# A change to a kernel

A Trainium2 kernel in raw Bass. Each change is traced through the code before it is run; then its result is given, and at the end why.

## The kernel

This version passes the check below. Parts that the changes do not touch are left out, as marked.

~~~python
from contextlib import ExitStack
import concourse.bass as bass
from concourse import mybir
F32 = mybir.dt.float32
BF16 = mybir.dt.bfloat16
ACT = mybir.ActivationFunctionType
ALU = mybir.AluOpType
AX = mybir.AxisListType
P = 128
B, S, D = 2, 1024, 256
T = B * S
KD = D // P
CH = 512
NCH = T // CH
# ... lines 15 to 31 left out
        self.core, self.stack = core, ExitStack()
# ... lines 33 to 40 left out
        core = self.core
# ... lines 42 to 45 left out
        for sem in self.sems:
            core.nc.gpsimd.sem_clear(sem)
        core.cleared += self.sems
    def sb(self, name, shape, dt=F32):
        return self.stack.enter_context(self.core.nc.sbuf_tensor(self.tag + name, shape, dt))
    def psum(self, name, shape, dt=F32):
        return self.stack.enter_context(self.core.nc.psum_tensor(self.tag + name, shape, dt))
    def sem(self, name):
        self.sems.append(self.core.nc.alloc_semaphore(self.tag + name))
        return self.sems[-1]
# ... lines 56 to 87 left out
def norm(core, consts, src, dst, center, weight=None, bias=None, add_to=None, prefetch=()):
    with core.scope() as s:
# ... lines 90 to 131 left out
        def _(dve):
            if center:
                for c in range(NCH):
                    dve.wait_ge(mean_ready, c + 1)
                    cs = slice(c * CH, (c + 1) * CH)
                    dve.tensor_tensor(dst[:, :, cs], src[:, :, cs],
                                      psum[:, c, :].unsqueeze(1).to_broadcast([P, KD, CH]),
                                      ALU.subtract).then_inc(centered, 1)
# ... lines 140 to 173 left out
UNITS = EB * NS
# ... lines 175 to 180 left out
def mixers(core, consts, xn, res, x, runs, post, source=None):
# ... lines 182 to 186 left out
    with core.scope() as s:
# ... lines 188 to 197 left out
        first = runs[0][0]
# ... lines 199 to 243 left out
        for kind, count in (("x", EB), ("conv", EB), ("rows", 1), ("dt", EB)):
# ... lines 245 to 273 left out
        def _(sp):
# ... lines 275 to 277 left out
            def store_rows(g):
                w = tile["rows", g, 0]
                sp.wait_ge(work_free[w % 2], w // 2 + 1)
                sp.dma_start(rows_d[g % 2], xd[BC0:XD, :]).then_inc(stored, 16)
                sp.wait_ge(stored, 16 * (g + 1))
# ... lines 283 to 288 left out
            sp.dma_start(w_in[:, :, 0:EI], dram[f"{first}_in"][:, :, 0:EI]).then_inc(in_x_loaded, 16)
            sp.dma_start(taps[:], dram[f"{first}_taps"]).then_inc(taps_loaded, 16)
# ... lines 291 to 293 left out
            sp.dma_start(w_x[:], dram[f"{first}_x"]).then_inc(x_loaded, 16)
            sp.dma_start(w_dt[:], dram[f"{first}_dt"]).then_inc(dt_loaded, 16)
            sp.dma_start(w_in[:, :, EI:2 * EI], dram[f"{first}_in"][:, :, EI:2 * EI]).then_inc(in_z_loaded, 16)
            sp.dma_start(w_out[:], dram[f"{first}_out"]).then_inc(out_loaded, 16)
# ... lines 298 to 461 left out
        def _(dve):
            def scan(g, i):
                unit = g * UNITS + i
                begin = 0.0 if CHUNKS[g][2] == 0 else state[:, i:i + 1]
                if CHUNKS[g][2] and i == 0:
                    dve.wait_ge(kept, (g + 1) // 2 * (UNITS // 2))
                    dve.wait_ge(kept_lent, (g + 1) // 2 * sum(LENT))
# ... lines 469 to 498 left out
            def center(c):
                dve.wait_ge(ln_mean, c + 1)
                dve.tensor_tensor(res[:, :, at(c)], x[:, :, at(c)], stat(c, 0).unsqueeze(1).to_broadcast([P, KD, CH]),
                                  ALU.subtract).then_inc(ln_centered, 1)
# ... lines 503 to 557 left out
        def _(act):
# ... lines 559 to 609 left out
            def store_rows(g):
                w = tile["rows", g, 0]
                if g:
                    act.wait_ge(stored, 16 * g)
                act.wait_ge(work_ready[w % 2], w // 2 + 1)
                act.activation(xd[:], bank(w)[0:XD], ACT.Copy).then_inc(work_free[w % 2], 1)
# ... lines 616 to 715 left out
        def _(pool):
# ... lines 717 to 721 left out
            def scale_res(c):
                pool.wait_ge(xn_ready, c + 1)
                pool.wait_ge(ln_rstd_ready, c + 1)
                for k in range(KD):
                    pool.tensor_tensor(res[:, k, at(c)], res[:, k, at(c)], ln_rstd[c % 2], ALU.mult).then_inc(res_ready, 1)
# ... lines 727 to 811 left out
H = 16
HD = D // H
SK = 64
QT = S // P
HB = P // HD
PAIRS = H // 2
def cross_attention(core, consts, name, x, causal):
    dram = core.dram
    with core.scope() as s:
# ... lines 821 to 841 left out
        banks = s.psum("banks", [P, 8, CH])
# ... lines 843 to 859 left out
        v_ready, vd_ready = s.sem("v_ready"), s.sem("vd_ready")
# ... lines 861 to 863 left out
        log_ready, rstd_ready, h_ready = s.sem("log_ready"), s.sem("rstd_ready"), s.sem("h_ready")
        q_ready, q_stored = s.sem("q_ready"), s.sem("q_stored")
        scored, maxed, spread_ready = s.sem("scored"), s.sem("maxed"), s.sem("spread_ready")
        turned, nmax_ready = s.sem("turned"), s.sem("nmax_ready")
# ... lines 868 to 872 left out
        TILES = CH // P
# ... lines 874 to 880 left out
        def _(sp):
# ... lines 882 to 891 left out
            if not causal:
                sp.wait_ge(mask_step, 5)
                for part in range(3):
                    sp.dma_start(maskb[part:part + 1, :, :], mask_parts[:, part, :]).then_inc(mask_stored, 16)
        @block.tensor
        def _(pe):
# ... lines 898 to 904 left out
            def values_of():
# ... lines 906 to 912 left out
                mm.then_inc(v_ready, 1)
# ... lines 914 to 937 left out
            def project(c):
                if c == 0:
                    pe.wait_ge(q_loaded, 16)
                pe.wait_ge(h_ready, KD * (c + 1))
# ... lines 942 to 950 left out
            def rows(c, i):
                b, n = c // BCH, c * TILES + i
# ... lines 953 to 960 left out
                if i >= 2:
                    pe.wait_ge(maxed, n - 1)
# ... lines 963 to 978 left out
            def turn(c):
                pe.wait_ge(spread_ready, TILES * (c + 1))
# ... lines 981 to 984 left out
                for i in range(TILES):
                    mm = pe.transpose(banks[:, GB + 2, i * P:(i + 1) * P],
                                      spread[:, i, :, :].rearrange("p r h -> p (r h)"), consts["ident"][:])
                mm.then_inc(turned, 1)
            def shift(c, k):
                b = c // BCH
                for r in range(HH):
                    if k == 0:
                        if r % 2 == 0:
                            pe.wait_ge(maxed, TILES * c + 3 + r // 2)
                    elif r % 2 == 0:
                        pe.wait_ge(probs_ready, 4 * c + r // 2 + 1)
                    pe.matmul(banks[:, SC + r, :], kd[r * VW:(r + 1) * VW, b, k, 2 * r:2 * r + 2, :],
                              q[r * VW:(r + 1) * VW, k, at(c)], start=True, stop=False)
# ... lines 999 to 1006 left out
                for r in range(HH):
                    mm = pe.matmul(banks[:, SC + r, :], pick[r * VW:(r + 1) * VW, k, :], nmax_t[r * VW:(r + 1) * VW, :],
# ... lines 1009 to 1011 left out
            def mix(c, k):
                b = c // BCH
                to, sums = mix_banks(k)
# ... lines 1015 to 1021 left out
                for r in range(HH):
                    mm = pe.matmul(banks[r * VW:(r + 1) * VW, to, :],
# ... lines 1024 to 1030 left out
                for r in range(HH):
                    mm = pe.matmul(banks[r * VW:(r + 1) * VW, sums, :], ones_pair[:].rearrange("p j e -> p (j e)"),
# ... lines 1033 to 1072 left out
        def _(dve):
            def center(c):
                dve.wait_ge(mean_ready, c + 1)
                dve.tensor_tensor(h[:, :, at(c)], x[:, :, at(c)],
                                  stat_bank(c, 0).unsqueeze(1).to_broadcast([P, KD, CH]), ALU.subtract)\
                   .then_inc(centered, 1)
            def scale(c):
                dve.wait_ge(rstd_ready, c + 1)
                dve.tensor_tensor(h[:, :, at(c)], h[:, :, at(c)],
                                  rstd[:, c % 2, :].unsqueeze(1).to_broadcast([P, KD, CH]), ALU.mult)\
                   .then_inc(h_ready, KD)
            def maxima(c, i):
                n = c * TILES + i
                dve.wait_ge(scored, n + 1)
                if n >= 2:
                    dve.wait_ge(spread_ready, n - 1)
                u = SC + 2 * (i % 2)
                dve.tensor_reduce(nmax[:, i % 2, :], banks[:, u:u + 2, :].rearrange("p c (h s) -> p (c h) s", s=SK),
                                  AX.X, ALU.max, negate=True).then_inc(maxed, 1)
# ... lines 1092 to 1104 left out
            dve.tensor_copy(ones_pair[:], consts["pair_mask"][:].unsqueeze(2).to_broadcast([P, 2, HD])).then_inc(made, 1)
# ... lines 1106 to 1112 left out
            else:
# ... lines 1114 to 1120 left out
                dve.tensor_tensor(rest, full, mask_parts[:, 0, :], ALU.subtract).then_inc(mask_step, 1)
# ... lines 1122 to 1124 left out
                dve.tensor_tensor(mask_parts[:, 2, :], rest, mask_parts[:, 1, :], ALU.subtract).then_inc(mask_step, 1)
# ... lines 1126 to 1133 left out
            dve.wait_ge(v_ready, 1)
            for b in range(B):
                for j in range(2):
                    last = dve.tensor_scalar(
                        vd[:, b, :, j, :],
                        banks[:, SC + 1, b * D:(b + 1) * D].rearrange("p (g j e) -> p g j e", j=2, e=HD)[:, :, j, :],
# ... lines 1140 to 1143 left out
            for c in range(NCH):
                maxima(c, 0)
                maxima(c, 1)
# ... lines 1147 to 1150 left out
                maxima(c, 2)
                maxima(c, 3)
# ... lines 1153 to 1160 left out
        def _(act):
# ... lines 1162 to 1166 left out
            def log_var(c):
                act.wait_ge(var_ready, c + 1)
                if c >= 2:
                    act.wait_ge(h_ready, KD * (c - 1))
# ... lines 1171 to 1179 left out
            def store_nmax(c):
                act.wait_ge(turned, c + 1)
# ... lines 1182 to 1184 left out
            def exp_scores(c, k):
                b = c // BCH
                for half in range(2):
# ... lines 1188 to 1191 left out
                    to = probs[:, k, 2 * half:2 * half + 2, :]
                    if causal:
                        act.activation(to, scores, ACT.Exp, scale=HD ** -0.5).then_inc(probs_ready, 1)
                    else:
                        act.activation(to, scores, ACT.Exp, scale=HD ** -0.5, bias=key_cols[:, b:b + 1])\
# ... lines 1197 to 1238 left out
        def _(pool):
# ... lines 1240 to 1249 left out
            def spread_max(c, i):
                n = c * TILES + i
                pool.wait_ge(maxed, n + 1)
                if c and i == 0:
                    pool.wait_ge(turned, c)
                pool.tensor_copy(spread[:, i, :, 0:H], nmax[:, i % 2, :].unsqueeze(1).to_broadcast([P, HH, H]))\
                    .then_inc(spread_ready, 1)
            def scale(c):
                pool.wait_ge(rstd_ready, c + 1)
                for k in range(KD):
                    pool.tensor_tensor(h[:, k, at(c)], h[:, k, at(c)], rstd[:, c % 2, :], ALU.mult).then_inc(h_ready, 1)
            pool.memset(spread[:, :, :, H:VW], 0.0)
# ... lines 1262 to 1273 left out
HH = 4
PARTS = 3
QPARTS, KPARTS = (0, 0, 0, 1, 1, 2), (0, 1, 2, 0, 1, 0)
STACK = len(QPARTS) * HD
VW = 32
SLOTS = 3
WEIGHT_BANKS = (2, 3, 7)
E = 8
F = 1024
FB = F // P
def self_attention(core, consts, x, h, res, lns, zero):
    dram = core.dram
    with core.scope() as s:
        w_qk = s.sb("w_qk", [P, KD, 2 * D])
        w_v = s.sb("w_v", [P, KD, D])
        w_o = s.sb("w_o", [P, KD, D])
        late = s.sb("late", [P, 2, P])
        lateb = s.sb("lateb", [P, 2, P], BF16)
        parts = s.sb("parts", [P, 2, PARTS, 4, CH], BF16)
        rest = s.sb("rest", [P, 2, CH])
# ... lines 1294 to 1303 stand in the diff
        on = s.sb("on", [P, B * QT, H, HD])
        square = probs[:, 0:HH, :].rearrange("p (c k) t -> p c k t", k=KD)
        rstd = probs[:, HH:2 * HH, :].rearrange("p (c r) t -> p c r t", r=2)
        banks = s.psum("banks", [P, 8, CH])
# ... lines 1308 to 1313 left out
        h_scaled, h_ready, res_ready = s.sem("h_scaled"), s.sem("h_ready"), s.sem("res_ready")
        rest_ready, cast = s.sem("rest_ready"), s.sem("cast")
        pads_made, ones_made, late_made = s.sem("pads_made"), s.sem("ones_made"), s.sem("late_made")
        ready, split, split3 = s.sem("ready"), s.sem("split"), s.sem("split3")
        parts_stored = [s.sem("parts_stored0"), s.sem("parts_stored1")]
        v_ready, v_free = s.sem("v_ready"), s.sem("v_free")
        stack_ready = [s.sem(f"stack_ready{n}") for n in range(SLOTS)]
# ... lines 1321 to 1327 stand in the diff
                                                    s.sem("out_free"))
        qk_d = core.nc.dram_tensor("qk_parts", (2, PARTS, H, HD, T), BF16, kind="Internal").ap()
        block = s.block()
        MAX_UNITS = [(t, 0) for t in range(QT)] + [(t, 1) for t in range(4, QT)]
        UNITS = [(t, 0) for t in range(4)] + [(t, 1) for t in range(QT)]
        NU = len(UNITS)
# ... lines 1334 to 1350 stand in the diff
        def _(sp):
            sp.dma_start(lns[:], dram["lns"]).then_inc(lns_loaded, 16)
            sp.dma_start(w_qk[:], dram["a0_qk"]).then_inc(qk_loaded, 16)
            sp.dma_start(w_v[:], dram["a0_v"]).then_inc(v_loaded, 16)
            sp.dma_start(late[:], dram["tri"]).then_inc(late_loaded, 16)
            sp.dma_start(w_o[:], dram["a0_o"]).then_inc(o_loaded, 16)
            def store_parts(c):
                sp.wait_ge(split3, 4 * (c + 1))
                for which in range(2):
                    for part in range(PARTS):
                        for k in range(KD):
                            sp.dma_start(
                                qk_d[which, part, k * HB:(k + 1) * HB, :, c * CH:(c + 1) * CH]
                                .rearrange("h e t -> (h e) t"),
                                parts[:, c % 2, part, which * KD + k, :]).then_inc(parts_stored[c % 2], 16)
            def load_set(q):
                g, b = q % NG, q // NG
                if q >= SLOTS:
                    sp.wait_ge(scored, (q - SLOTS + 1) * TILES)
                for stored in parts_stored:
                    sp.wait_ge(stored, (b + 1) * STORES)
                for which, stack, order in ((0, stack_q, QPARTS), (1, stack_k, KPARTS)):
                    for r, part in enumerate(order):
# ... lines 1374 to 1397 stand in the diff
                if c >= 2:
                    pe.wait_ge(ln_centered, c - 1)
                for k in range(KD):
# ... lines 1401 to 1411 left out
            def project(c, m):
                if c == 0 and m == 0:
                    pe.wait_ge(qk_loaded, 16)
                if m == 0:
                    pe.wait_ge(h_ready, KD * (c + 1))
                if c == 2:
                    pe.wait_ge(rest_ready, 4 + 4)
# ... lines 1419 to 1422 left out
                elif c:
                    pe.wait_ge(rest_ready, 4 * (c - 1) + m + 1)
                for k in range(KD):
# ... lines 1426 to 1448 stand in the diff
                if i >= 2:
                    pe.wait_ge(max_read, i - 1)
                w = min((t + 1) * P - half * CH, CH)
                bank = banks[:, i % 2, :]
                mm = pe.matmul(bank[:, 0:w], stack_q[0:STACK, q % SLOTS, j, t * P:(t + 1) * P],
                               stack_k[0:STACK, q % SLOTS, j, half * CH:half * CH + w], start=True, stop=True)
                if t // 4 == half:
# ... lines 1456 to 1479 stand in the diff
                w = (half + 1) * CH - q0
                bank = banks[:, WEIGHT_BANKS[i % len(WEIGHT_BANKS)], :]
                mm = pe.matmul(bank[:, 0:w], stack_k[:, q % SLOTS, j, t * P:(t + 1) * P],
                               stack_q[:, q % SLOTS, j, q0:q0 + w], start=True, stop=True)
# ... lines 1484 to 1487 left out
            def mix_heads(q, u):
# ... lines 1489 to 1492 left out
                pe.wait_ge(exp_done, q * TILES + (u + 1) * HH)
                w = (half + 1) * CH - max(t * P, half * CH)
                for j in range(HH):
                    mm = pe.matmul(banks[j * VW:(j + 1) * VW, 4 + half, CH - w:CH], v[:, b * QT + t, g * HH + j, :],
                                   probs[:, u % 2 * HH + j, 0:w], start=(t == 0), stop=(t == 4 * half + 3))
                mm.then_inc(pv_done, 1)
            def turn_out(q, half):
                pe.wait_ge(ot_copied, 2 * q + half + 1)
                pe.wait_ge(misc_read, misc["out", q, half])
                for t in range(QT // 2):
# ... lines 1503 to 1510 left out
            mean(2)
            mean(3)
            for m in range(4):
# ... lines 1514 to 1543 stand in the diff
            for t in range(B * QT):
                bank = banks[:, t // 2 % 4, :]
                if t % 2 == 0 and t >= 8:
                    pe.wait_ge(ot_stored, t // 2 - 3)
# ... lines 1548 to 1552 left out
            pe.wait_ge(ot_stored, B * QT // 2)
# ... lines 1554 to 1564 left out
        def _(dve):
            dve.sem_inc(out_free, 4)
            def center(c):
                dve.wait_ge(ln_mean, c + 1)
                dve.tensor_tensor(res[:, :, tok(c)], x[:, :, tok(c)],
                                  banks[:, MEANS[c], :].unsqueeze(1).to_broadcast([P, KD, CH]),
                                  ALU.subtract).then_inc(ln_centered, 1)
            def scale_h(c):
# ... lines 1573 to 1578 left out
                for k in range(KD):
                    dve.wait_ge(h_scaled, KD * c + k + 1)
                    dve.tensor_scalar(h[:, k, tok(c)], h[:, k, tok(c)], lns[:, 1, k:k + 1], None, ALU.add)\
                       .then_inc(h_ready, 1)
            def remainder(c, m):
                i = 4 * c + m
                dve.wait_ge(split, i + 1)
                if i >= 2:
                    dve.wait_ge(split3, i - 1)
# ... lines 1588 to 1619 stand in the diff
                dve.wait_ge(o_ready, 2 * q + half + 1)
                dve.reciprocal(rden[:, half], m[:, :, :, HD:HD + 1]).then_inc(rden_ready, 1)
                dve.wait_ge(rden_ready, 2 * q + half + 1)
                t0 = b * QT + half * QT // 2
                dve.tensor_tensor(on[:, t0:t0 + QT // 2, g * HH:(g + 1) * HH, :], m[:, :, :, 0:HD],
                                  rden[:, half].to_broadcast([P, QT // 2, HH, HD]), ALU.mult).then_inc(misc_read, 1)
# ... lines 1626 to 1637 left out
            scale_h(2)
            scale_h(3)
            dve.wait_ge(late_loaded, 16)
            dve.tensor_copy(lateb[:], late[:]).then_inc(late_made, 1)
# ... lines 1642 to 1664 stand in the diff
                    for m in range(KD):
                        dve.wait_ge(res_ready, KD * NCH)
                        dve.wait_ge(out_ready, c2 * 4 + 2 * j + m + 1)
                        r = res[:, m, bass.ds(c2 * 2 * CH + j * CH, CH)]
                        dve.tensor_tensor(r, banks[:, 2 * j + m, :], r, ALU.add).then_inc(out_free, 1)
        @block.scalar
        def _(act):
# ... lines 1672 to 1676 left out
            def rstd_of(c):
                act.wait_ge(ln_var, c + 1)
                if c >= 2:
                    act.wait_ge(h_ready, KD * (c - 1))
# ... lines 1681 to 1690 left out
            def split_qk(c, m):
# ... lines 1692 to 1694 left out
                act.wait_ge(ready, i + 1)
                act.activation(parts[:, c % 2, 0, m, :], banks[:, QK_BANKS[c][m], :], ACT.Copy,
                               scale=HD ** -0.5 if m < KD else 1.0).then_inc(split, 1)
            def cast_rest(c, m):
# ... lines 1699 to 1709 stand in the diff
            square_x(1)
            rstd_of(0)
            rstd_of(1)
            for c in range(NCH):
# ... lines 1714 to 1716 left out
                        cast_rest(c, m - 1)
                    if c < 2 and m == 1 + c:
                        square_x(c + 2)
                cast_rest(c, 3)
# ... lines 1721 to 1728 stand in the diff
                w = (half + 1) * CH - max(t * P, half * CH)
                i = q * TILES + u * HH + j
                unit = q * NU + u
                if j == 0 and unit >= 2:
# ... lines 1733 to 1736 left out
            def copy_out(q, half):
                act.wait_ge(pv_done, q * NU + (4 if half == 0 else NU))
# ... lines 1739 to 1741 left out
            for q in range(NSETS):
                for u in range(NU):
# ... lines 1744 to 1749 left out
            copy_out(NSETS - 1, 1)
            for t2 in range(B * QT // 2):
# ... lines 1752 to 1756 left out
        def _(pool):
            def last_part(c, m):
                i = 4 * c + m
                pool.wait_ge(cast, i + 1)
                pool.tensor_tensor(parts[:, c % 2, 2, m, :], rest[:, m % 2, :], parts[:, c % 2, 1, m, :], ALU.subtract)\
                    .then_inc(split3, 1)
            def scale_res(c):
                pool.wait_ge(h_ready, KD * (c + 1))
                pool.wait_ge(res_rstd, c + 1)
# ... lines 1766 to 1786 stand in the diff
W2ROW = FB * D
RING = 8
def experts(core, consts, h, res, x, xs_d, blank):
    dram = core.dram
    with core.scope() as s:
        NT = B * QT
        w_gate = s.sb("w_gate", [P, KD, E])
        b2 = s.sb("b2", [E, D])
        before = s.sb("before", [P, E, E])
# ... lines 1796 to 1802 left out
        shifted, prob, rank, kept, gate, picked, mask, count = (small[:, n] for n in range(8))
# ... lines 1804 to 1815 left out
        ht = s.sb("ht", [P, NT, D])
        gate_t = s.sb("gate_t", [E, T])
        xs = s.sb("xs", [P, 2, 2, D])
        xt = s.sb("xt", [P, 2, KD, NSL])
        hidden = s.sb("hidden", [P, 2, FB, NSL])
        ys = s.sb("ys", [P, 2, 2, D])
        rows_in = s.sb("rows_in", [P, RING, 2, D])
        half_y = s.sb("half_y", [P, 2, D])
        y = s.sb("y", [P, 4, D])
        banks = s.psum("banks", [P, 8, CH])
        up = banks[:, 0:4, :].rearrange("p b (f t) -> p (b f) t", f=2)
        turned = banks[:, 4:6, :].rearrange("p b (f t) -> p (b f) t", f=2)
# ... lines 1828 to 1833 left out
        ys_d = core.nc.dram_tensor("moe_out_rows", (NB * NSL, D), F32, kind="Internal").ap()
# ... lines 1835 to 1851 left out
        LOADS = ((w_gate, "moe_gate"), (b2, "moe_b2"), (before, "moe_before"), (again, "moe_again"),
                 (sizes, "moe_sizes"), (order, "moe_order"), (ahead, "moe_ahead"))
        @block.sync
        def _(sp):
# ... lines 1856 to 1865 left out
            def store_rows(b):
                sp.wait_ge(ys_ready, b + 1)
                sp.dma_start(ys_d[b * NSL:(b + 1) * NSL, :].rearrange("(s p) d -> p s d", p=P),
                             ys[:, b % 2, :, :]).then_inc(ys_stored[b % 2], 16)
# ... lines 1870 to 1875 left out
            for b in range(NB):
# ... lines 1877 to 1881 left out
                store_rows(b)
        @block.tensor
        def _(pe):
# ... lines 1885 to 1890 left out
            for t in range(NT):
                if t >= 4 and t % 2 == 0:
                    pe.wait_ge(ht_ready, t // 2 - 1)
                for k in range(KD):
                    mm = pe.transpose(turned[:, t % 4, k * P:(k + 1) * P], h[:, k, t * P:(t + 1) * P],
# ... lines 1896 to 1918 left out
            def first(b):
# ... lines 1920 to 1929 left out
            def second(b):
# ... lines 1931 to 1934 left out
                for half in range(2):
                    for f in range(FB):
                        mm = pe.matmul(down[:, b % 2, half * D:(half + 1) * D],
                                       hidden[:, b % 2, f, half * P:(half + 1) * P],
                                       w2[:, b % 2, f * D:(f + 1) * D],
# ... lines 1940 to 1943 left out
            first(0)
            for b in range(NB):
                if b + 1 < NB:
                    first(b + 1)
# ... lines 1948 to 1950 left out
            def bias(t2):
                if t2 >= 2:
                    pe.wait_ge(half_ready, 2 * t2 - 2)
                for t in (2 * t2, 2 * t2 + 1):
                    mm = pe.matmul(turned[:, t % 4, :], gate_t[:, t * P:(t + 1) * P], b2[:], start=True, stop=True)
# ... lines 1956 to 1970 left out
        def _(dve):
# ... lines 1972 to 1991 left out
            link(dve.tensor_tensor(pairs[1], pairs[1], before[:].unsqueeze(1).to_broadcast([P, NT, E, E]), ALU.mult))
# ... lines 1993 to 2000 left out
            running = count.rearrange("p t e -> p (t e)")
# ... lines 2002 to 2006 left out
            link(dve.tensor_tensor(flat_slot, running, totals, ALU.subtract))
# ... lines 2008 to 2011 left out
            link(dve.tensor_tensor(blocks[:, 2, :], blocks[:, 1, :], blocks[:, 0, :], ALU.subtract))
# ... lines 2013 to 2050 left out
            for t in range(NT):
# ... lines 2052 to 2055 left out
                dve.scalar_tensor_tensor(out=half_y[:, t % 2, :], in0=rows_in[:, t % RING, 0, :],
                                         scalar=share[:, 0, t:t + 1], in1=turned[:, t % 4, :],
# ... lines 2058 to 2068 left out
        def _(act):
# ... lines 2070 to 2075 left out
            for t2 in range(NT // 2):
                act.wait_ge(turned_ready, t2 + 1)
                act.activation(ht[:, 2 * t2:2 * t2 + 2, :], turned[:, 2 * (t2 % 2):2 * (t2 % 2) + 2, :], ACT.Copy)\
# ... lines 2079 to 2111 left out
def coupling(core, consts, r, x, out):
    dram = core.dram
    CYCLES = 3
    with core.scope() as s:
        w1 = s.sb("w1", [P, KD, D])
# ... lines 2117 to 2147 left out
        def part(n):
            return slice(n % NCH * CH, (n % NCH + 1) * CH)
        @block.sync
        def _(sp):
            for t, key in LOADS:
                sp.dma_start(t[:], dram[key]).then_inc(loaded, 16)
            for c in range(NCH):
                sp.wait_ge(done, c + 1)
                sp.dma_start(out[:, :, part(c)], x[:, :, part(c)]).then_inc(stored, 16)
            sp.wait_ge(stored, 16 * NCH)
        @block.tensor
        def _(pe):
            def first(n, m):
# ... lines 2161 to 2164 left out
                for q in range(KD):
                    mm = pe.matmul(psum[:, 2 * (n % 2) + m, :], w1[:, q, m * P:(m + 1) * P], r[:, q, part(n)],
# ... lines 2167 to 2175 left out
            def third(n):
# ... lines 2177 to 2179 left out
                pe.matmul(psum[0:64, 6, :], w3[:], h2[:, part(n)], start=True, stop=True).then_inc(m3, 1)
            def fourth(n):
# ... lines 2182 to 2186 left out
                pe.matmul(psum[:, 7, :], w4b[:, 1, :], h3[:, part(n)], start=True, stop=True).then_inc(m4, 1)
# ... lines 2188 to 2214 left out
        def _(act):
            def store_first(n, m):
                act.wait_ge(m1, n * KD + m + 1)
                act.activation(h1[:, m, part(n)], psum[:, 2 * (n % 2) + m, :], ACT.Gelu, bias=b12[:, m:m + 1]).then_inc(a1, 1)
            def store_second(n):
                act.wait_ge(m2, n + 1)
                act.activation(h2[:, part(n)], psum[:, 4 + n % 2, :], ACT.Gelu, bias=b12[:, 2:3]).then_inc(a2, 1)
            def store_third(n):
                act.wait_ge(m3, n + 1)
                act.activation(h3[:, part(n)], psum[0:64, 6, :], ACT.Gelu, bias=b3[:, 0:1]).then_inc(a3, 1)
            def store_fourth(n):
# ... lines 2226 to 2228 left out
                act.activation(tf[:, part(n)], psum[:, 7, :], ACT.Tanh, bias=one_each[:, 0:1], scale=0.5).then_inc(a4, 1)
# ... lines 2230 to 2255 left out
        def _(dve):
            count = [1]
            def link(ins):
                count[0] += 1
                ins.then_inc(step, 1)
                dve.wait_ge(step, count[0])
# ... lines 2262 to 2271 left out
            for y in range(CYCLES):
                for c in range(NCH):
# ... lines 2274 to 2284 left out
                    dve.tensor_tensor(rc[:, 1, :], rc[:, 1, :], twist[:, c % 2, 0, :], ALU.subtract).then_inc(moved, 1)
# ... lines 2286 to 2314 left out
def layout(i):
# ... lines 2316 to 2342 left out
    first = (np.arange(E * B * QT) % (B * QT) == 0)
# ... lines 2344 to 2360 left out
    part = np.arange(P)
# ... lines 2362 to 2375 left out
        core = Core(nc, ctx, dram)
        def sb(name, shape, dt=F32):
            return ctx.enter_context(nc.sbuf_tensor(name, shape, dt))
# ... lines 2379 to 2431 left out
~~~

## The check

Each version is built for the chip and then run in the instruction-level simulator with its race detector on. The run must end, and the outputs must be finite and agree with the reference within bounds. A version can fail by a data race, a semaphore race, a deadlock, NaN or inf, wrong values, a read of memory that it has not written, or a refusal by the build. The simulator fills memory that was never written with NaN and refuses most reads of bytes that still belong to an earlier tile.

## Change 1, to the kernel above

~~~diff
--- before.py
+++ after.py
@@ -1294,10 +1294,10 @@
         v = s.sb("v", [P, B * QT, H, VW])
         stack_q = s.sb("stack_q", [STACK + PARTS, SLOTS, HH, S], BF16)
         stack_k = s.sb("stack_k", [STACK + PARTS, SLOTS, HH, S], BF16)
-        umax = s.sb("umax", [P, 2, HH, QT])
+        umax = s.sb("umax", [P, 2, 2, HH, QT // 2])
         late_max = s.sb("late_max", [P, 2, HH, QT // 2])
-        row = s.sb("row", [HH * QT, 2, PARTS, P], BF16)
-        row_rest = s.sb("row_rest", [HH * QT, P])
+        row = s.sb("row", [HH * QT // 2, 2, 2, PARTS, P], BF16)
+        row_rest = s.sb("row_rest", [HH * QT // 2, 2, P])
         probs = s.sb("probs", [P, 2 * HH, CH])
         ot = s.sb("ot", [P, 2, CH])
         rden = s.sb("rden", [P, 2, QT // 2, HH, 1])
@@ -1321,7 +1321,7 @@
         row_split = s.sem("row_split")
         max_ready, max_read, maxed = s.sem("max_ready"), s.sem("max_read"), s.sem("maxed")
         turned, row_ready, misc_read = s.sem("turned"), s.sem("row_ready"), s.sem("misc_read")
-        row_stored = [s.sem("row_stored0"), s.sem("row_stored1")]
+        row_stored = [[s.sem(f"row_stored{half}{n}") for n in range(2)] for half in range(2)]
         scored, exp_done, pv_done, ot_copied = s.sem("scored"), s.sem("exp_done"), s.sem("pv_done"), s.sem("ot_copied")
         o_ready, rden_ready = s.sem("o_ready"), s.sem("rden_ready")
         ot_ready, ot_stored, out_ready, out_free = (s.sem("ot_ready"), s.sem("ot_stored"), s.sem("out_ready"),
@@ -1334,17 +1334,24 @@
         NSETS = H // HH * B
         NG = H // HH
         QK_BANKS = ((0, 1, 2, 3), (0, 1, 2, 3), (2, 3, 7, 4), (2, 3, 7, 4))
-        V_BANKS = (5, 6)
+        V_BANKS = (0, 1, 5, 6, 5, 6, 5, 5)
+        VP = B * QT // 2
         MEANS, VARS = (4, 5, 4, 5), (6, 7, 6, 7)
         TILES = NU * HH
-        MAX_STEP = 5
-        misc = {("max", 0): 0}
+        AHEAD = 24
+        FIRST_SET = (8, 8, 8, 6, 5, 5, 5, 5, 5, 5, 6, 6)
+        def before(q, u):
+            if q == 0:
+                return AHEAD + sum(FIRST_SET[:u])
+            return min((q + 1) * TILES + u * HH, NSETS * TILES)
+        misc = {("max", 0, 0): 0}
         for q in range(NSETS):
+            misc["max", q, 1] = len(misc)
             if q:
                 misc["out", q - 1, 1] = len(misc)
             misc["out", q, 0] = len(misc)
             if q + 1 < NSETS:
-                misc["max", q + 1] = len(misc)
+                misc["max", q + 1, 0] = len(misc)
         misc["out", NSETS - 1, 1] = len(misc)
         STORES = 2 * PARTS * KD * 16
         @block.sync
@@ -1374,24 +1381,27 @@
                         sp.dma_start(stack[r * HD:(r + 1) * HD, q % SLOTS, :, :],
                                      qk_d[which, part, g * HH:(g + 1) * HH, :, b * S:(b + 1) * S]
                                      .rearrange("h e t -> e h t")).then_inc(stack_ready[q % SLOTS], 16)
-            def store_rows(q):
-                sp.wait_ge(row_ready, q + 1)
+            def store_rows(q, half):
+                sp.wait_ge(row_ready, 2 * q + half + 1)
                 for part in range(PARTS):
-                    sp.dma_start(stack_q[STACK + part:STACK + part + 1, q % SLOTS, :, :],
-                                 row[:, q % 2, part, :]).then_inc(row_stored[q % 2], 16)
+                    for j in range(HH):
+                        sp.dma_start(stack_q[STACK + part:STACK + part + 1, q % SLOTS, j, half * CH:(half + 1) * CH],
+                                     row[j * (QT // 2):(j + 1) * (QT // 2), q % 2, half, part, :])\
+                          .then_inc(row_stored[half][q % 2], 16)
             store_parts(0)
             store_parts(1)
             load_set(0)
             store_parts(2)
+            store_parts(3)
+            store_rows(0, 0)
             load_set(1)
-            store_parts(3)
+            store_rows(0, 1)
             load_set(2)
-            store_rows(0)
-            for q in range(NSETS):
-                if q + 1 < NSETS:
-                    store_rows(q + 1)
-                if q + SLOTS < NSETS:
-                    load_set(q + SLOTS)
+            for q in range(1, NSETS):
+                store_rows(q, 0)
+                store_rows(q, 1)
+                if q - 1 + SLOTS < NSETS:
+                    load_set(q - 1 + SLOTS)
         @block.tensor
         def _(pe):
             def mean(c):
@@ -1426,23 +1436,27 @@
                     mm = pe.matmul(banks[:, QK_BANKS[c][m], :], w_qk[:, k, m * P:(m + 1) * P], h[:, k, tok(c)],
                                    start=(k == 0), stop=(k == KD - 1))
                 mm.then_inc(ready, 1)
-            def values(t):
-                if t == 0:
+            def values(p):
+                if p == 0:
                     pe.wait_ge(v_loaded, 16)
+                    pe.wait_ge(rest_ready, 4 + 2)
+                if p == 2:
                     pe.wait_ge(res_log, 4)
                     pe.wait_ge(ln_centered, 4)
-                if t >= 2:
-                    pe.wait_ge(v_free, t - 1)
-                for k in range(KD):
-                    mm = pe.matmul(banks[:, V_BANKS[t % 2], 0:D], h[:, k, t * P:(t + 1) * P], w_v[:, k, :],
-                                   start=(k == 0), stop=(k == KD - 1))
+                    pe.wait_ge(h_ready, KD * NCH)
+                if p >= 4:
+                    pe.wait_ge(v_free, p if p == VP - 1 else p - 1)
+                for t in range(2 * p, 2 * p + 2):
+                    for k in range(KD):
+                        mm = pe.matmul(banks[:, V_BANKS[p], t % 2 * D:(t % 2 + 1) * D], h[:, k, t * P:(t + 1) * P],
+                                       w_v[:, k, :], start=(k == 0), stop=(k == KD - 1))
                 mm.then_inc(v_ready, 1)
-            def max_tile(q, k):
+            def max_tile(i):
+                q, k = i // TILES, i % TILES
                 u, j = k // HH, k % HH
                 t, half = MAX_UNITS[u]
-                i = q * TILES + k
                 if q == 0 and k == 0:
-                    pe.wait_ge(rest_ready, 4 + 2)
+                    pe.wait_ge(v_free, 2)
                     pe.wait_ge(late_made, 1)
                 if k == 0:
                     pe.wait_ge(stack_ready[q % SLOTS], (q // SLOTS + 1) * (12 * 16))
@@ -1456,24 +1470,27 @@
                     mm = pe.matmul(bank[:, w - P:w], consts["identb"][:], lateb[:, 0, :], start=False,
                                    stop=True, skip_group_check=True)
                 mm.then_inc(max_ready, 1)
-            def turn_max(q):
-                pe.wait_ge(maxed, q + 1)
-                if q == 0:
-                    pe.wait_ge(v_free, B * QT)
-                if q:
-                    pe.wait_ge(misc_read, misc["max", q])
-                pe.transpose(banks[0:HH * QT, 6, 0:P], umax[:, q % 2, :, :].rearrange("p j t -> p (j t)"),
+            def turn_max(q, half):
+                if half:
+                    pe.wait_ge(maxed, q + 1)
+                else:
+                    pe.wait_ge(max_read, q * TILES + TILES // 3)
+                if q == 0 and half == 0:
+                    pe.wait_ge(v_free, 6)
+                else:
+                    pe.wait_ge(misc_read, misc["max", q, half])
+                pe.transpose(banks[0:HH * QT // 2, 6, 0:P], umax[:, q % 2, half, :, :].rearrange("p j t -> p (j t)"),
                              consts["ident"][:]).then_inc(turned, 1)
             def weight_tile(q, u, j):
                 t, half = UNITS[u]
                 i = q * TILES + u * HH + j
                 if q == 0 and u == 0 and j == 0:
                     pe.wait_ge(rest_ready, 4 * NCH)
-                    pe.wait_ge(v_free, B * QT)
+                    pe.wait_ge(v_free, VP)
                     pe.wait_ge(pads_made, 2)
                     pe.wait_ge(ones_made, 1)
-                if u == 0 and j == 0:
-                    pe.wait_ge(row_stored[q % 2], (q // 2 + 1) * (PARTS * 16))
+                if u in (0, 4) and j == 0:
+                    pe.wait_ge(row_stored[half][q % 2], (q // 2 + 1) * (PARTS * HH * 16))
                 if i >= len(WEIGHT_BANKS):
                     pe.wait_ge(exp_done, i - len(WEIGHT_BANKS) + 1)
                 q0 = max(t * P, half * CH)
@@ -1514,30 +1531,38 @@
                 project(1, m)
             variance(2)
             variance(3)
+            values(0)
+            values(1)
             for c in range(2, NCH):
                 for m in range(4):
                     project(c, m)
-            for k in range(TILES):
-                max_tile(0, k)
-                if k % 3 == 2:
-                    values(k // 3)
-            turn_max(0)
+            values(2)
+            values(3)
+            for i in range(AHEAD):
+                max_tile(i)
+                if i in (3, 8):
+                    values(4 + i // 8)
+                if i == TILES // 3:
+                    turn_max(0, 0)
+                if i in (18, 21):
+                    values(6 + i // 20)
             for q in range(NSETS):
                 for u in range(NU):
+                    first, count = before(q, u), before(q, u + 1) - before(q, u)
                     for j in range(HH):
                         weight_tile(q, u, j)
-                        if q + 1 < NSETS and u * MAX_STEP + j < TILES:
-                            max_tile(q + 1, u * MAX_STEP + j)
-                    if q + 1 < NSETS and u * MAX_STEP + HH < TILES:
-                        max_tile(q + 1, u * MAX_STEP + HH)
+                        for i in range(first + j * count // HH, first + (j + 1) * count // HH):
+                            max_tile(i)
                     if u:
                         mix_heads(q, u - 1)
+                    if q and u == 0 or not q and u == 2:
+                        turn_max(q, 1)
                     if q and u == 2:
                         turn_out(q - 1, 1)
                     if u == 7:
                         turn_out(q, 0)
-                    if q + 1 < NSETS and u == 10:
-                        turn_max(q + 1)
+                    if q + 1 < NSETS and u == 8:
+                        turn_max(q + 1, 0)
                 mix_heads(q, NU - 1)
             turn_out(NSETS - 1, 1)
             pe.wait_ge(misc_read, len(misc))
@@ -1588,32 +1613,32 @@
                 dve.scalar_tensor_tensor(out=rest[:, m % 2, :], in0=banks[:, QK_BANKS[c][m], :],
                                          scalar=HD ** -0.5 if m < KD else 1.0, in1=parts[:, c % 2, 0, m, :],
                                          op0=ALU.mult, op1=ALU.subtract).then_inc(rest_ready, 1)
-            def maxima(q, k):
+            def maxima(i):
+                q, k = i // TILES, i % TILES
                 u, j = k // HH, k % HH
                 t, half = MAX_UNITS[u]
-                i = q * TILES + k
                 w = min((t + 1) * P - half * CH, CH)
-                to = umax[:, q % 2, j, t:t + 1] if half == 0 else late_max[:, q % 2, j, t - 4:t - 3]
+                to = umax[:, q % 2, t // 4, j, t % 4:t % 4 + 1] if half == 0 else late_max[:, q % 2, j, t - 4:t - 3]
                 dve.wait_ge(max_ready, i + 1)
                 dve.tensor_reduce(to, banks[:, i % 2, 0:w], AX.X, ALU.max).then_inc(max_read, 1)
             def finish_max(q):
                 dve.wait_ge(max_read, (q + 1) * TILES)
-                dve.tensor_tensor(umax[:, q % 2, :, 4:8], umax[:, q % 2, :, 4:8], late_max[:, q % 2, :, :], ALU.max)\
+                dve.tensor_tensor(umax[:, q % 2, 1, :, :], umax[:, q % 2, 1, :, :], late_max[:, q % 2, :, :], ALU.max)\
                    .then_inc(maxed, 1)
-            def store_row(q):
-                dve.wait_ge(turned, q + 1)
+            def store_row(q, half):
+                n = 2 * q + half
+                dve.wait_ge(turned, n + 1)
                 if q >= 2:
-                    dve.wait_ge(row_stored[q % 2], q // 2 * (PARTS * 16))
-                low = banks[0:HH * QT, 6, 0:P]
-                dve.tensor_scalar(row[:, q % 2, 0, :], low, -1.0, None, ALU.mult).then_inc(row_split, 1)
-                dve.wait_ge(row_split, 2 * q + 1)
-                dve.scalar_tensor_tensor(out=row_rest[:], in0=low, scalar=-1.0, in1=row[:, q % 2, 0, :],
+                    dve.wait_ge(row_stored[half][q % 2], q // 2 * (PARTS * HH * 16))
+                low, r, left = banks[0:HH * QT // 2, 6, 0:P], row[:, q % 2, half], row_rest[:, half, :]
+                dve.tensor_scalar(r[:, 0, :], low, -1.0, None, ALU.mult).then_inc(row_split, 1)
+                dve.wait_ge(row_split, 2 * n + 1)
+                dve.scalar_tensor_tensor(out=left, in0=low, scalar=-1.0, in1=r[:, 0, :],
                                          op0=ALU.mult, op1=ALU.subtract).then_inc(misc_read, 1)
-                dve.wait_ge(misc_read, misc["max", q] + 1)
-                dve.tensor_copy(row[:, q % 2, 1, :], row_rest[:]).then_inc(row_split, 1)
-                dve.wait_ge(row_split, 2 * q + 2)
-                dve.tensor_tensor(row[:, q % 2, 2, :], row_rest[:], row[:, q % 2, 1, :], ALU.subtract)\
-                   .then_inc(row_ready, 1)
+                dve.wait_ge(misc_read, misc["max", q, half] + 1)
+                dve.tensor_copy(r[:, 1, :], left).then_inc(row_split, 1)
+                dve.wait_ge(row_split, 2 * n + 2)
+                dve.tensor_tensor(r[:, 2, :], left, r[:, 1, :], ALU.subtract).then_inc(row_ready, 1)
             def norm_heads(q, half):
                 g, b = q % NG, q // NG
                 m = banks[:, 6, :].rearrange("p (t j e) -> p t j e", t=QT // 2, j=HH)
@@ -1642,23 +1667,30 @@
             for c in range(2, NCH):
                 for m in range(4):
                     remainder(c, m)
-            for k in range(TILES):
-                maxima(0, k)
-            finish_max(0)
-            store_row(0)
+            for i in range(AHEAD):
+                maxima(i)
+                if i == TILES // 3:
+                    store_row(0, 0)
             for q in range(NSETS):
-                if q + 1 < NSETS:
-                    for k in range(TILES):
-                        maxima(q + 1, k)
-                        if q and k == 17:
-                            norm_heads(q - 1, 1)
-                        if k == 42:
-                            norm_heads(q, 0)
-                    finish_max(q + 1)
-                    store_row(q + 1)
-                else:
-                    norm_heads(q - 1, 1)
-                    norm_heads(q, 0)
+                if q:
+                    finish_max(q)
+                for u in range(NU):
+                    if q and u == 1:
+                        store_row(q, 1)
+                    for i in range(before(q, u), before(q, u) + 2):
+                        if i < before(q, u + 1):
+                            maxima(i)
+                    if q and u == 3:
+                        norm_heads(q - 1, 1)
+                    if u == 8:
+                        norm_heads(q, 0)
+                    if q + 1 < NSETS and u == 9:
+                        store_row(q + 1, 0)
+                    for i in range(before(q, u) + 2, before(q, u + 1)):
+                        maxima(i)
+                    if not q and u == 2:
+                        finish_max(q)
+                        store_row(q, 1)
             norm_heads(NSETS - 1, 1)
             with dve.Fori(0, NCH // 2) as c2:
                 for j in range(2):
@@ -1699,11 +1731,10 @@
                 i = 4 * c + m
                 act.wait_ge(rest_ready, i + 1)
                 act.activation(parts[:, c % 2, 1, m, :], rest[:, m % 2, :], ACT.Copy).then_inc(cast, 1)
-            def store_v(t):
-                act.wait_ge(v_ready, t + 1)
-                if t == 0:
-                    act.wait_ge(pads_made, 2)
-                act.activation(v[:, t, :, 0:HD], banks[:, V_BANKS[t % 2], 0:D].rearrange("p (h e) -> p h e", h=H),
+            def store_v(p):
+                act.wait_ge(v_ready, p + 1)
+                act.activation(v[:, 2 * p:2 * p + 2, :, 0:HD],
+                               banks[:, V_BANKS[p], :].rearrange("p (t h e) -> p t h e", t=2, h=H),
                                ACT.Copy).then_inc(v_free, 1)
             act.preload_act_table_set("natural_log_exp_and_others")
             square_x(0)
@@ -1721,8 +1752,10 @@
                 if c == 1:
                     rstd_of(2)
                     rstd_of(3)
-            for t in range(B * QT):
-                store_v(t)
+                    store_v(0)
+                    store_v(1)
+            for p in range(2, VP):
+                store_v(p)
             act.wait_ge(res_ready, KD * NCH)
             def exp_tile(q, u, j):
                 t, half = UNITS[u]
@@ -1766,21 +1799,16 @@
                 for k in range(KD):
                     pool.tensor_tensor(res[:, k, tok(c)], res[:, k, tok(c)], rstd[:, c % 2, 1, :], ALU.mult)\
                         .then_inc(res_ready, 1)
+            pool.memset(stack_k[STACK:STACK + PARTS, :, :, :], 1.0).then_inc(ones_made, 1)
+            pool.wait_ge(ones_made, 1)
             pool.memset(zero[:], 0.0)
-            pool.memset(v[:, :, :, HD + 1:VW], 0.0).then_inc(pads_made, 1)
-            pool.memset(v[:, :, :, HD:HD + 1], 1.0).then_inc(pads_made, 1)
-            for c in range(2):
+            for c in range(NCH):
                 for m in range(4):
                     last_part(c, m)
                 scale_res(c)
-            for c in range(2, NCH):
-                for m in range(4):
-                    last_part(c, m)
-                if c == 2:
-                    pool.wait_ge(split3, 4 * (c + 1))
-                    pool.memset(stack_k[STACK:STACK + PARTS, :, :, :], 1.0).then_inc(ones_made, 1)
-                    pool.wait_ge(ones_made, 1)
-                scale_res(c)
+                if c == 1:
+                    pool.memset(v[:, :, :, HD + 1:VW], 0.0).then_inc(pads_made, 1)
+                    pool.memset(v[:, :, :, HD:HD + 1], 1.0).then_inc(pads_made, 1)
 NSL = 256
 NB = (2 * T + E * (NSL - 1)) // NSL
 W1ROW = KD * F + FB
~~~

### Trace

1. Hunks in order.
- Allocations: `umax` becomes [P,2,2,HH,4], `row` [16,2,2,3,128] bf16, `row_rest` [16,2,128].
- Semaphores: `row_stored` becomes a 2×2 grid, [half][q%2].
- Constants: eight `V_BANKS`, `VP`=8, `AHEAD`, `FIRST_SET`, `before`, and new `misc` ordinals.
- SP: `store_rows(q, half)` issues 12 DMAs; the order of stores and set loads moves.
- PE: `values(p)` fills a bank with two token tiles; `max_tile(i)` takes a global index; `turn_max` is per half; `weight_tile` waits are per half; the main order changes.
- DVE: `maxima(i)`, `finish_max`, `store_row(q, half)` and a new interleave.
- ACT: `store_v(p)` loses the `pads_made` wait; two calls move into c == 1.
- Pool: the memset of ones goes first and the pad memsets come after c == 1.

2. Counts. NSETS = 8, NU = 12, TILES = 48. `FIRST_SET` sums to 8+8+8+6+30+12 = 72, so `before(0,12)` = 96 = `before(1,0)`. For q = 3, `before` runs 192 to 240, four per unit. For q = 6 it ends at 384, and q = 7 gives empty ranges. No max tile is skipped or repeated. DVE covers the same range as two tiles and then the remainder, guarded by `if i < before(q, u + 1)`.

3. Do the `misc` ordinals follow both engines? They are max00=0, max01=1, out00=2, max10=3, max11=4, out01=5, out10=6, max20=7. PE order is turn_max(0,0), turn_max(0,1) at u=2, turn_out(0,0) at u=7, turn_max(1,0) at u=8, turn_max(1,1) at u=0 of set 1, turn_out(0,1) at u=2. DVE releases bank 6 with store_row(0,0), store_row(0,1), norm_heads(0,0), store_row(1,0), store_row(1,1), norm_heads(0,1). The two orders agree. Set 7 ends with out70 and out71, so `len(misc)` is reached.

4. Does the early transpose read finished maxima? Half 0 needs t = 0..3, which are k = 0..15; `max_read, q * TILES + TILES // 3` is q·48+16. Half 1 waits `maxed, q + 1`. `finish_max(0)` follows u=2, when `before(0,3)` = 48, so its wait for 48 is met. For q ≥ 1 it opens the set with (q+1)·48 tiles already issued. Maxima of q+2 overwrite `umax[:, q % 2]` only after DVE has passed both `store_row(q, ·)` calls, which wait on `turned`.

5. Can PE and DVE block each other? In set 0, `turn_max(0,0)` follows max_tile(16) and needs 16 reads and `v_free` 6; DVE stops after maxima(16), which PE has already issued. `turn_max(0,1)` closes u=2, before tile 48, and DVE reaches `finish_max(0)` after 47. In a middle set, turn_max(q,1) closes u=0 and DVE waits for it at u=1 after the maxima of u=0. turn_out(q-1,1) closes u=2 and DVE takes it after at most two tiles of u=3. turn_out(q,0) closes u=7 and is met in u=8. turn_max(q+1,0) closes u=8 needing 16 tiles (set 0 has 79-48 = 31, later sets 36) and is met in u=9. PE never awaits a read that DVE places behind one of these stops. Where `copy_out` is called on ACT is left out and not altered.

6. V banks. values(0) and values(1) use banks 0 and 1 after `rest_ready, 4 + 2`, so remainders (1,0) and (1,1) have read them. Each remainder waits for `split`, so ACT's read is over too. max_tile(0) waits `v_free, 2` before reusing them. Tiles p=2 and p=3 use banks 5 and 6 after `res_log` and `ln_centered` 4. p=4 waits 3, p=5 waits 4, p=6 waits 5, and p=7 waits 7 because p=6 also used bank 5. `turn_max(0,0)` waits 6, which covers p=5 in bank 6.
The second `start=True` in one bank clears its bits. The Trainium skill's PSUM page says it clears bits and not data, and the first tile's k loop is complete by then, so its sums stay.

7. Does the early `store_v(0)` stall ACT? It stands after `cast_rest(1,3)` and `rstd_of(3)`. PE issues values(0) after variance(3), needing rest 6, and those casts are already behind ACT. PE then projects c = 2 without needing a later ACT step first. values(0) and values(1) read tokens 0..511, whose `h` project(0) awaited; values(2) adds `h_ready, KD * NCH`.

8. Pads. ACT writes `v[..., 0:HD]` and Pool writes columns 16 and 17..31, which are disjoint bytes. PE reads `v` only after `pads_made, 2` and `v_free, VP` in the first weight tile. The ones memset covers partitions 96..98 of `stack_k`, while set loads write rows 0..95; PE waits `ones_made`. Its old `split3` wait guarded no bytes of this tensor that the printed lines show.

9. Row stores. The source is four partitions × 128, the destination one row of 512 at head j, half·512; element order (t, p) matches the columns. The sum is 3·4·16 = 192, which is `PARTS * HH * 16`. Set 0 waits 192 at u=0 for half 0 and at u=4 for half 1, since `UNITS[4]` is (0,1). Set 2 waits 384. Half-0 weight tiles read only queries below 512, so the store to the upper half does not touch them.
Slot reuse: load_set(3) waits `scored` 48 before store_rows(3,·) is issued, so set 0's reads are over. `row[:, q % 2, half]` is rewritten after `q // 2 * 192`.

10. SP progress. load_set(0) needs only parts 0 and 1. load_set(1) precedes `store_rows(0, 1)`, and tile 48 needs slot 1 in u=3. load_set(2) follows row_ready 2, reached by u=2, and tile 96 needs it in set 1. For q=1, load_set(3) waits `scored` 48, and tile 144 comes at set 2. No cycle appears. The `parts_stored` waits of 192 in load_set(1) were already passed by load_set(0).

11. DVE chains in `store_row`. n = 2q+half, and `row_split` waits 2n+1 and 2n+2 match two increments per call. `misc_read` + 1 covers `left` before the copy. Each scalar_tensor_tensor has one PSUM input, bank 6, and one SBUF input, both from partition 0. The transpose output is 16 partitions of bank 6, which is legal.

12. Space. Growth is 1536 bytes in `row` and 512 in `row_rest`. The printed tensors of this scope add to 161,792 bytes per partition; if `x`, `h` and `res` are three fp32 arrays of 16,384, that makes 210,944; the SBUF page gives about 208 KiB as usable. Sizes of `consts`, `lns` and `zero` are left out, so the total cannot be formed. It remains an open risk, not a shown fault.

13. Weighing. No race, cycle or count mismatch shows in the printed lines. The riskiest new access is the half-0 transpose of `umax` while half-1 maxima are still being written; `max_read, q * TILES + TILES // 3` with the separate half index closes it. The forecast is a pass, with SBUF space as the main doubt.

Verdict before the run: it passes the check (chance of passing: 82 in 100).

### Result

The version passed the check. It also gave the right result on a Trainium2 chip.

## Why change 1 passed

A near version failed with a data race:

~~~text
RaceCondition: Serialization hazard (Pool instruction with Q7 core 6 writing SBUF partitions 96-111 then Pool instruction with Q7 core 0 writing SBUF partitions 96-111): the earlier instruction is Pool instruction #818 and engine Pool is only synchronized with Pool instructions through #817 when the current instruction issues; two Q7 cores both reading, or both writing, the same 16 SBUF partitions at the same time can corrupt data and hang the Pool engine (seen on trn2 hardware). Make the Pool engine wait for the earlier instruction's completion before it issues the current one.
Earlier instruction:
[cut]
~~~

From that version to this one:

~~~diff
--- before.py
+++ after.py
@@ -1800,6 +1800,7 @@
                     pool.tensor_tensor(res[:, k, tok(c)], res[:, k, tok(c)], rstd[:, c % 2, 1, :], ALU.mult)\
                         .then_inc(res_ready, 1)
+            pool.memset(stack_k[STACK:STACK + PARTS, :, :, :], 1.0).then_inc(ones_made, 1)
+            pool.wait_ge(ones_made, 1)
             pool.memset(zero[:], 0.0)
-            pool.memset(stack_k[STACK:STACK + PARTS, :, :, :], 1.0).then_inc(ones_made, 1)
             for c in range(NCH):
                 for m in range(4):
~~~

The easiest place to break is the `stack_k` memset on Pool. `STACK` is 6·16 = 96, so `stack_k[STACK:STACK + PARTS, :, :, :]` starts at partition 96. By the settled rule that Q7 cores count from the operand's start partition, core 0 writes it. `zero[:]` starts at 0, so core 6 writes its partitions 96-111. The tensors differ, yet the message makes two cores writing the same 16 partitions a hazard. The Trainium skill's GPSIMD page adds that consecutive Pool instructions are no barrier between cores.

The near version put `pool.memset(zero[:], 0.0)` directly before the ones memset. Its message names core 6 first, then core 0, with Pool synchronized only through #817; #818 is likely the zero memset. This version issues the ones memset first, and `pool.wait_ge(ones_made, 1)` holds the zero memset until core 0 has finished. Being synchronized through #817 at that spot suggests that what came before was already complete.

The earlier passing kernel had protection on both sides: `pool.wait_ge(split3, 4 * (c + 1))` before the memset and the `ones_made` wait after it. Dropping the `split3` wait is safe here because the memset moved to the front. The new order without its wait: not run.

The trace in hindsight. The forecast was right. Recounting confirms 72, 96, 31, 36, 192, 384 and 161,792. The pass was reached without closing the Pool risk, though. Step 8 put the ones memset on "partitions 96..98" and said the old `split3` wait "guarded no bytes of this tensor", but did not ask which Q7 core writes those partitions or what its Pool neighbours write. Step 1 omitted the added `pool.wait_ge(ones_made, 1)`, and step 13 named the `umax` transpose as riskiest. Steps 3 to 7, 9 and 10 soundly close the bank, row and progress risks. Steps 5 and 12 rested partly on left-out lines (`copy_out` placement; sizes of `consts`, `lns`, `zero`). The result settles the space doubt.

To carry over. When a Pool memset with a nonzero start partition is moved or loses a wait, count its Q7 cores from that start and check that a completion wait, an explicit drain or a draining barrier separates it from each neighbouring Pool instruction writing the same 16 partitions through another core, even in a different tensor.
